# A change to a kernel

A Trainium2 kernel in raw Bass. Each change is traced through the code before it is run; then its result is given, and at the end why.

## The inputs

The reference program's inputs, by name, type and shape:

~~~text
x: float32 [4, 750, 128]
L0_tok_Wl: float32 [124, 128]
L0_tok_bl: float32 [124]
L0_tok_bias: float32 [128]
L0_tok_Wc: float32 [512, 128, 31]
L0_tok_bc: float32 [512]
L0_tok_W2: float32 [128, 512]
L0_tok_b2: float32 [128]
L0_attn_W_qkv: float32 [128, 192]
L0_attn_W_out: float32 [64, 128]
L0_attn_b_out: float32 [128]
L0_ffn_Wa: float32 [3, 160, 160]
L0_ffn_ba: float32 [3, 160]
L0_ffn_Ws: float32 [3, 160, 160]
L0_ffn_bs: float32 [3, 160]
L1_attn_k: float32 [8, 128, 60, 60]
L1_attn_v: float32 [8, 128, 60, 60]
L1_attn_w_qkvs: float32 [128, 128]
L1_attn_fc_w: float32 [128, 128]
L1_attn_fc_b: float32 [128]
L1_attn_gamma: float32 [128]
L1_attn_beta: float32 [128]
L1_ffn_router_w: float32 [64, 128]
L1_ffn_bias: float32 [64]
L1_ffn_shared_w_gate: float32 [2, 64, 128]
L1_ffn_shared_w_up: float32 [2, 64, 128]
L1_ffn_shared_w_down: float32 [2, 128, 64]
L1_ffn_w_gate: float32 [64, 64, 128]
L1_ffn_w_up: float32 [64, 64, 128]
L1_ffn_w_down: float32 [64, 128, 64]
~~~

## The kernel

This version passes the check below. Parts that the changes do not touch are left out, as marked.

~~~python
from contextlib import ExitStack, contextmanager
import numpy as np
import concourse.bass as bass
from concourse import mybir
F32 = mybir.dt.float32
F16 = mybir.dt.float16
ALU = mybir.AluOpType
ACT = mybir.ActivationFunctionType
AX = mybir.AxisListType.X
B, T_IN, C = 4, 750, 128
HEADS, TAPS = 4, 31
HID = 512
MC = HID // 128
T = T_IN - TAPS + 1
P = 120
R = T // P
HALF = T // 2
LEFT = (TAPS - 1) // 2
WT = 94
WIN = WT + TAPS - 1
NW = 8
GW = 4
TP = NW * WT
KEYS = 7200
KW = 128
KT = KEYS // KW
TAIL = KEYS - KT * KW
CH = 4 * KW
NCH = KEYS // CH
TILES = KT + 1
CHUNKS = NCH + 1
MAXIMA = NCH * R + 1
E, FF, TOPK = 64, 64, 6
CAP = int(B * T * TOPK * 2.0 / E)
PAIRS = E // 2
NSEQ = PAIRS + 1
MT = 480
NMC = B * T // MT
# ... lines 39 to 42 left out
X_SCALE = 16.0
# ... lines 44 to 63 left out
def layer_order(b):
    steps = side_steps(b)
    slots = 3 * MC * 4
    for i in range(slots):
        first, last = 2, slots
# ... lines 69 to 74 left out
        for kind, at, what, k in steps:
# ... lines 76 to 82 left out
PAIR_S = {x: n + 1 for n, x in enumerate([("transpose", 0), ("value", 0)] + [("score", r) for r in range(R)]
                                         + [("transpose", 1)])}
# ... lines 85 to 90 stand in the diff
    def link(self, ins):
        ins.then_inc(self.sem, 1)
# ... lines 93 to 105 stand in the diff
    def take(self, *shape, dtype=F32):
        n = int(np.prod(shape))
        words = n if dtype == F32 else (n + 1) // 2
        assert self.at + words <= self.words, (self.at + words, self.words)
        piece = self.tensor[:, self.at:self.at + words]
        self.at += words
        if dtype != F32:
            piece = piece.bitcast(dtype)[:, 0:n]
        if len(shape) == 2:
            piece = piece.rearrange("p (a b) -> p a b", a=shape[0])
        if len(shape) == 3:
            piece = piece.rearrange("p (a b c) -> p a b c", a=shape[0], b=shape[1])
        return piece
def tower(nc, d, out, stop_after=9):
    ctx = ExitStack()
    with ctx:
        def sb(name, shape, dt=F32):
            return ctx.enter_context(nc.sbuf_tensor(name, shape, dt))
        def sem(name):
            return ctx.enter_context(nc.semaphore(name))
        ps = ctx.enter_context(nc.psum_tensor("ps", [128, 8, 512], F32))
        h = sb("h", [P, B * R, C])
        xres = sb("xres", [P, B * R, C])
        gates = sb("gates", [128, B * T], F16)
        ident = sb("ident", [128, 128])
        ones = sb("ones", [128, 128])
        ones16 = sb("ones16", [128, 128], F16)
        causal = sb("causal", [P, P])
        before = sb("before", [P, P], F16)
# ... lines 135 to 137 left out
        rows = sb("rows", [P, 6, C])
        rw_sb = sb("rw_sb", [128, E])
        rb_sb = sb("rb_sb", [1, E])
        g0 = sb("g0", [128, 128])
        m0 = sb("m0", [128, 128])
        g1 = sb("g1", [128, 128])
        m1 = sb("m1", [128, 128])
        zrow = sb("zrow", [1, 512], F16)
        carry = sb("carry", [P, E])
        stats = sb("stats", [P, R, 6])
        mv = sb("mv", [P, R, 2])
        rstd = sb("rstd", [P, R])
# ... lines 150 to 152 left out
        idle = sb("idle", [P, 1])
# ... lines 154 to 156 left out
        den = sb("den", [P, R])
        rden = sb("rden", [P, R])
# ... lines 159 to 170 left out
        region_k.at = 0
# ... lines 172 to 175 left out
        q_hi = region_b.take(B, T, dtype=F16)
        q_lo = region_b.take(B, T, dtype=F16)
# ... lines 178 to 184 left out
        region_c = Region(sb("region_c", [128, 8060]), 8060)
# ... lines 186 to 188 left out
        wo_sb = region_c.take(128)[0:64]
        w1_sb = region_c.take(128)
# ... lines 191 to 197 stand in the diff
        prT = region_c.take(T)[0:P]
        at_c = region_c.at
        region_c.at = 0
        wc_f = [region_c.take(WPIECE) for _ in range(2)]
        region_c.at = 0
        p_hi = [region_c.take(T, dtype=F16) for _ in range(2)]
        p_lo = [region_c.take(T, dtype=F16) for _ in range(2)]
        region_c.at = at_c
# ... lines 206 to 224 left out
        region_c.at = at_c
# ... lines 226 to 228 left out
        vf_tail = region_c.take(TAIL)
        shift = [region_c.take(R, P, dtype=F16)[0:P] for _ in range(2)]
# ... lines 231 to 267 stand in the diff
        s = {n: sem(n) for n in names}
        s_wc = [sem(f"wc_in{u}") for u in range(2)]
# ... lines 270 to 274 left out
        def bank(n, parts=128):
            return ps[0:parts, n]
        def two(n, parts=128):
            return ps[0:parts, n:n + 2, 0:HALF]
        def halves(ap):
            return ap.rearrange("p (a b) -> p a b", a=2)
        def stage_end(eng, n):
            eng.drain()
            eng.sem_inc(s["stage"], 1)
            eng.wait_ge(s["stage"], 5 * n)
# ... lines 285 to 288 left out
        def taps_of(n):
            odd = 8 - n % 2
            piece = wc_f[n % 2][:, 0:(8 + odd) * 128].rearrange("p (t c) -> p t c", c=128)
# ... lines 292 to 297 stand in the diff
            (wq_sb, "WqT"), (wk_sb, "WkT"), (wv_sb, "WvT"), (wo_sb, "Wo"),
            (w1_sb, "W1"), (fc_sb, "fcT"), (bc_sb, "bc"), (w2_sb, "W2T"), (causal, "causal"),
            (before, "before"), (rw_sb, "rwT"), (rb_sb, "rb"),
# ... lines 301 to 306 left out
        def _(sp):
            sp.dma_start(xt, d["xT"][0]).then_inc(s["x_in"], 16)
            for dst, name in mix_loads:
                sp.dma_start(dst[:], d[name]).then_inc(s["mix_in"], 16)
            for dst, name in const_loads:
                sp.dma_start(dst[:], d[name]).then_inc(s["const_in"], 16)
            for n, name in enumerate(row_loads):
                sp.dma_start(rows[:, n, :], d[name].partition_broadcast(P)).then_inc(s["const_in"], 16)
# ... lines 315 to 360 left out
        def _(pool):
# ... lines 362 to 377 left out
            for n in range(2 * MC):
                m, half = divmod(n, 2)
# ... lines 380 to 392 left out
            def power_of_variance(n):
                pool.wait_ge(s["var_ready"], n)
                own.link(g.tensor_tensor(vare[:], mv[:, :, 1], eps[:], ALU.add))
                g.tensor_tensor(rstd[:], vare[:], power[:], ALU.pow).then_inc(s["rstd_ready"], 1)
# ... lines 397 to 399 left out
            for b in range(B):
# ... lines 401 to 410 left out
                def split(c2, u):
                    at = bass.ds(c2 * (2 * CH) + u * CH, CH)
                    pool.wait_ge(s_kf[u], 16 * ((NCH // 2) * b + c2 + 1))
                    pool.wait_ge(s["ones_ready"], 1)
                    own.link(g.tensor_copy(kh[:, at], kf[u]))
                    g.tensor_tensor(kl[:, at], kf[u], kh[:, at], ALU.subtract).then_inc(s["klo_ready"], 1)
                if b == 0:
                    for c in range(NCH):
                        for k, (what, r) in enumerate(ATTN_STEPS):
                            if what == "norm" and k // 2 == c - 1:
# ... lines 421 to 429 stand in the diff
                hi, lo = ((wg_hi, wg_lo), (wu_hi, wu_lo), (wd_hi, wd_lo))[n // NWP]
                pool.wait_ge(s_wf[n % 2], 16 * (n // 2 + 1))
                own.link(g.tensor_scalar(wf[n % 2], wf[n % 2], X_SCALE, None, ALU.mult))
# ... lines 433 to 441 stand in the diff
            def low_part(n, u):
                pool.wait_ge(s["a_hi_ready"], n + 1)
                g.tensor_tensor(a_lo[u], ac[u], a_hi[u], ALU.subtract).then_inc(s["a_lo_ready"], 1)
# ... lines 445 to 450 left out
        def _(act):
# ... lines 452 to 457 left out
            def mix(b, what, k):
# ... lines 459 to 465 left out
                elif what == "band":
                    act.wait_ge(s["shared_full"], SHARED[MIX, b, what, k])
                    a.activation(bandT, bank(SB, WIN)[:, 0:HEADS * WT], ACT.Copy).then_inc(s["shared_free"], 1)
                elif what == "split":
# ... lines 470 to 473 left out
                    a.activation(ys[b % 2][2][0], xsum, ACT.Copy).then_inc(s["y_hi_done"], 1)
            def attn(b, what, k):
                bk = attn_banks(b)
                if (what, k) in PAIR_S and what != "value":
                    if what == "score":
# ... lines 479 to 482 left out
                        if k >= 3:
                            last = a.activation(pr[:, HALF:(k + 1) * P], bank(bk + 1, P)[:, 0:(k - 2) * P],
# ... lines 485 to 491 stand in the diff
                    a.activation(halves(qg), two(bk + 2), ACT.Copy).then_inc(s["t_free"], 1)
                elif (what, k) == ("query", 1):
                    act.wait_ge(s["t_full"], NT * b + PAIR_T[what, k])
                    a.activation(halves(q_hi[:, b, :]), two(bk + 2), ACT.Copy).then_inc(s["q_hi_done"], 1)
# ... lines 496 to 501 left out
            def weights(n):
                m, half = divmod(n, 2)
# ... lines 504 to 532 left out
            def exponentials(b, t, u, parts=KW):
# ... lines 534 to 539 left out
                a.activation(halves(p_hi[u][0:parts]), st, ACT.Exp).then_inc(s["p_hi_ready"], 1)
                a.activation(st, st, ACT.Exp).then_inc(s["exp_sum"], 1)
            def values_high(b, c, parts=KW):
                n = CHUNKS * b + 1 + c
                act.wait_ge(s["vps_ready"], 2 + n + 1)
                if isinstance(c, int) and c < 0:
                    a.activation(v_hi[b % 2][0:TAIL, KT, 0:C], bank(5, TAIL)[:, 0:C], ACT.Copy
                                 ).then_inc(s["vh_ready"], 1)
                else:
# ... lines 549 to 554 stand in the diff
                    attn(B - 1, what, k)
                values_high(0, c)
            for b in range(B):
                exponentials(b, 0, 0)
# ... lines 559 to 585 stand in the diff
            def silu(n, u):
                act.wait_ge(s["gate_ps"], n + 1)
                act.wait_ge(s["up_free"], n + 1)
                a.activation(sg[u], bank(3 * u)[:, 0:MT], ACT.Silu, scale=1 / X_SCALE).then_inc(s["silu_done"], 1)
            def high_part(n, u):
                act.wait_ge(s["a_ready"], n + 1)
                act.wait_ge(s["down_done"], n + 1)
                a.activation(a_hi[u], ac[u], ACT.Copy).then_inc(s["a_hi_ready"], 1)
# ... lines 594 to 606 left out
        def _(dve):
# ... lines 608 to 645 left out
            def weights(n):
                m, half = divmod(n, 2)
# ... lines 648 to 666 left out
            def product_done(b, m, p):
                dve.wait_ge(s["prod_full"], 3 * (MC * b + m) + p + 1)
                if p == 0:
                    own.link(v.tensor_scalar(even_sb, bank(0)[:, 0:HALF + 1], 1 / W_SCALE, None, ALU.mult))
                    dve.sem_inc(s["prod_free"], 1)
                elif p == 1:
# ... lines 673 to 676 left out
                    dve.sem_inc(s["prod_free"], 1)
                    selu(b, m, 0, z_even)
                else:
                    own.link(v.scalar_tensor_tensor(out=z_odd, in0=bank(2)[:, 0:HALF], scalar=1 / W_SCALE,
                                                    in1=z_odd, op0=ALU.mult, op1=ALU.add))
                    dve.sem_inc(s["prod_free"], 1)
                    selu(b, m, 1, z_odd)
            def down(b, k):
                dve.wait_ge(s["shared_full"], SHARED[DOWN, b, "h", k])
                own.link(v.tensor_tensor(h[:, b * R + 3 * k:b * R + 3 * k + 3, :],
# ... lines 687 to 693 stand in the diff
                v.memset(idle[:], 0.0)
                for r in range(R):
# ... lines 696 to 706 stand in the diff
                if (what, k) == ("norm", 0):
                    layer_norm(xn, x, 3 * b + 1)
                    dve.sem_inc(s["xn_ready"], 1)
# ... lines 710 to 714 left out
                elif what == "score":
# ... lines 716 to 723 left out
                    dve.sem_inc(s["nmax_ready"], 1)
# ... lines 725 to 738 left out
                    dve.sem_inc(s["xn_ready"], 1)
# ... lines 740 to 766 left out
            def maximum_of(b, c, r):
                dve.wait_ge(s["mx_ps"], MAXIMA * b + 1 + R * c + r + 1)
                bk = 7 if b == 0 and r % 2 == 0 else 4
                v.tensor_reduce(mxk[:, r, bass.ds(c + 1, 1)], bank(bk, P), AX, ALU.max).then_inc(s["mx_free"], 1)
            def values_low(b, c):
                dve.wait_ge(s["vh_ready"], CHUNKS * b + 1 + c + 1)
                v.tensor_tensor(v_lo[b % 2][:, bass.ds(c * 4, 4), 0:C], bank(5).rearrange("p (t c) -> p t c", c=C),
                                v_hi[b % 2][:, bass.ds(c * 4, 4), 0:C], ALU.subtract).then_inc(s["vl_ready"], 1)
# ... lines 775 to 779 left out
            def prepare_tail(b):
                dve.wait_ge(s["vh_ready"], CHUNKS * b + 1)
                v.tensor_tensor(v_lo[b % 2][0:TAIL, KT, 0:C], bank(5, TAIL)[:, 0:C], v_hi[b % 2][0:TAIL, KT, 0:C],
                                ALU.subtract).then_inc(s["vl_ready"], 1)
                dve.wait_ge(s["mx_ps"], MAXIMA * b + 1)
                v.tensor_reduce(mxk[:, :, 0], bank(4, P)[:, 0:R * TAIL].rearrange("p (r k) -> p r k", r=R),
                                AX, ALU.max).then_inc(s["mx_free"], 1)
            def shifts(b):
                dve.wait_ge(s["mx_free"], 1 + MAXIMA * (b + 1))
                own.link(v.tensor_reduce(nm[:], mxk, AX, ALU.max, negate=True))
# ... lines 790 to 795 stand in the diff
                    maximum_of(0, c, r)
# ... lines 797 to 801 left out
            shifts(0)
# ... lines 803 to 816 stand in the diff
                    last = v.reciprocal(rden[:, r:r + 1], ps[0:P, 6 + r // 3, o + C:o + C + 1])
                own.link(last)
                for r in range(R):
                    o = (r % 3) * (C + 1)
                    x = xres[:, b * R + r, :]
                    last = v.scalar_tensor_tensor(out=x, in0=ps[0:P, 6 + r // 3, o:o + C],
# ... lines 823 to 883 stand in the diff
            def product(n, u, m):
# ... lines 885 to 890 left out
                dve.wait_ge(s["down_done"], n + 1)
# ... lines 892 to 898 stand in the diff
                own.link(v.scalar_tensor_tensor(out=ac[0], in0=sg[0], scalar=A_SCALE * 0.5 / X_SCALE,
                                                in1=bank(1)[:, 0:MT], op0=ALU.mult, op1=ALU.mult))
                dve.sem_inc(s["up_free"], 1)
                dve.sem_inc(s["a_ready"], 1)
# ... lines 903 to 909 left out
                dve.sem_inc(s["fin_ready"], 1)
        @block.tensor
        def _(pe):
            mm = nc.tensor.matmul
# ... lines 914 to 944 left out
            def attn(b, what, k):
                bk = attn_banks(b)
# ... lines 947 to 956 left out
                if what == "transpose":
                    pe.wait_ge(s["xn_ready"], 2 * b + k + 1)
                    src = xn if k == 0 else xres[:, b * R:(b + 1) * R, :]
                    for r in range(R):
                        last = nc.tensor.transpose(bank(bk + r // 3)[:, (r % 3) * P:(r % 3 + 1) * P], src[:, r, :],
                                                   ident[0:P, 0:P])
# ... lines 963 to 981 stand in the diff
                    for t in range(k + 1):
                        last = nc.tensor.transpose(bank(bk + 2 + t // 3, P)[:, (t % 3) * P:(t % 3 + 1) * P],
                                                   pr[:, t * P:(t + 1) * P], ident[0:P, 0:P])
# ... lines 985 to 1011 left out
            for n, (what, k) in enumerate(MIX_STEPS):
                mix(0, what, k)
                if n == 1:
# ... lines 1015 to 1018 left out
                    mm(bank(6)[:, 384:512], w1_sb, fc_sb, start=True, stop=True).then_inc(s["wprod_ps"], 1)
            pe.wait_ge(s["wprod_sb"], 1)
            for b in range(B):
                for m, p, quarter, steps in layer_order(b):
                    conv(b, m, p, quarter)
                    for kind, at, what, k in steps:
# ... lines 1025 to 1027 left out
                            attn(at, what, k)
                        if kind == DOWN:
# ... lines 1030 to 1040 stand in the diff
                for t in range(4):
                    last = mm(bank(5)[:, t * C:(t + 1) * C], vf[u][:, t * KW:(t + 1) * KW], m1[:],
                              start=True, stop=True)
                last.then_inc(s["vps_ready"], 1)
            def maximum_of(b, c2, u, r):
                pe.wait_ge(s["klo_ready"], 2 + CHUNKS * b + 2 * c2 + u + 2)
                pe.wait_ge(s["mx_free"], MAXIMA * b + 1 + R * (2 * c2 + u) + r + (b > 0))
                bk = 7 if b == 0 and r % 2 == 0 else 4
                mm(bank(bk, P), q_hi[:, b, r * P:(r + 1) * P], k_hi[b % 2][:, bass.ds(c2 * (2 * CH) + u * CH, CH)],
                   start=True, stop=True).then_inc(s["mx_ps"], 1)
            def prepare_tail(b):
                pe.wait_ge(s_tail, 32 * (b + 1))
                pe.wait_ge(s["vl_ready"], CHUNKS * b + 1)
                mm(bank(5, TAIL)[:, 0:C], vf_tail, m1[:], start=True, stop=True).then_inc(s["vps_ready"], 1)
                pe.wait_ge(s["klo_ready"], 2 + CHUNKS * b + 1)
# ... lines 1056 to 1060 left out
            def key_scores(b, t, u, parts=KW):
                first = isinstance(t, int) and t < 2
# ... lines 1063 to 1112 left out
            for b in range(B):
                pe.wait_ge(s["klo_ready"], 2 + CHUNKS * (b + 1))
                pe.wait_ge(s["vl_ready"], 1 + CHUNKS * (b + 1))
                pe.wait_ge(s["shift_ready"], b + 1)
                key_scores(b, 0, 0)
# ... lines 1118 to 1123 stand in the diff
                    for t in range(8):
                        if last and t == 7:
                            key_scores(b, KT, 0, TAIL)
                        else:
                            key_scores(b, 8 * i + t + 1, (t + 1) % 2)
                        u = t // 4
                        if b + 1 < B:
                            maximum_of(b + 1, i, u, (0, 2, 3, 5)[t % 4])
# ... lines 1132 to 1169 stand in the diff
            with pe.Fori(0, NMC) as c:
                xh, xl = x_hi[:, bass.ds(c * MT, MT)], x_lo[:, bass.ds(c * MT, MT)]
                gt = gates[:, bass.ds(c * MT, MT)]
# ... lines 1173 to 1218 left out
def _laid_out(i):
# ... lines 1220 to 1223 left out
    half = GW * WT
# ... lines 1225 to 1260 left out
    at = t + np.arange(TAPS) - LEFT
# ... lines 1262 to 1280 left out
~~~

## The check

Each version is built for the chip and then run in the instruction-level simulator with its race detector on. The run must end, and the outputs must be finite and agree with the reference within bounds. A version can fail by a data race, a semaphore race, a deadlock, NaN or inf, wrong values, a read of memory that it has not written, or a refusal by the build. The simulator fills memory that was never written with NaN and refuses most reads of bytes that still belong to an earlier tile. The race detector takes semaphore waits and drains, with what follows from them, as order. Queue order serves between TensorE's matmuls and transposes, except in the row-tile case below; on another engine it does not order a compute instruction's write after an earlier compute instruction's read, whatever the distance. It also counts as data races, when nothing orders them, two engines on one PSUM bank and 32-partition quadrant, reads included; two matmuls from different row tiles of one tiling mode into one bank and quadrant; and two Pool instructions in which different Q7 cores both read or both write the same 16 partitions, the cores being counted from each operand's start partition. A wait on an engine's compute instruction covers its earlier compute instructions. Most reads of SBUF or PSUM bytes last written under another tensor's name are refused, padding included.

## Change 1, to the kernel above

~~~diff
--- before.py
+++ after.py
@@ -85,6 +85,20 @@
 PAIR_T = {x: n + 1 for n, x in enumerate([("query", 0)] + [x for r in range(R) for x in (("turn", r), ("weigh", r))]
                                          + [("query", 1)])}
 NS, NT = len(PAIR_S), len(PAIR_T)
+EIGHTS = KEYS // KW // 8
+FIRST, LAST = 3, EIGHTS - 1
+POST_STEPS = [("dve", "sum", 0, 0), ("dve", "stats", 0, 0), ("dve", "gamma", 0, 2), ("dve", "beta", 0, 3),
+              ("dve", "add", 0, 4), ("dve", "stats", 1, 5), ("dve", "norm", 0, 6),
+              ("pe", "x", 0, 7), ("act", "x", 0, 8), ("pe", "x", 1, 11), ("act", "x", 1, 12), ("dve", "low", 0, 13),
+              ("pe", "logits", 0, 15), ("dve", "logits", 0, 16), ("act", "exp", 0, 17), ("dve", "exp", 0, 17),
+              ("dve", "top", 0, 18), ("dve", "choose", 0, 19), ("dve", "share", 0, 20),
+              ("pe", "place", 0, 23), ("dve", "place", 0, 23), ("dve", "gates", 0, 49),
+              ("pe", "gates", 0, 51), ("act", "gates", 0, 52), ("dve", "gates", 1, 53),
+              ("pe", "gates", 1, 55), ("act", "gates", 1, 56), ("dve", "gates", 2, 56)]
+POST_USE = {(what, k): n + 1 for n, (what, k) in enumerate((what, k) for e, what, k, _ in POST_STEPS if e == "pe")}
+NPOST = len(POST_USE)
+def post_steps(engine, slot=None):
+    return [(what, k) for e, what, k, at in POST_STEPS if e == engine and slot in (None, at)]
 class Order:
     def __init__(self, eng, sem):
         self.eng, self.sem, self.base, self.n = eng, sem, 0, 0
@@ -93,13 +107,13 @@
         self.n += 1
         self.eng.wait_ge(self.sem, self.base + self.n)
     @contextmanager
-    def loop(self, count, per):
-        before = self.base + self.n
-        with self.eng.Fori(0, count) as i:
+    def loop(self, first, end, per):
+        before = self.base + self.n - first * per
+        with self.eng.Fori(first, end) as i:
             self.base, self.n = before + i * per, 0
             yield i
             assert self.n == per, f"the body links {self.n} times, not {per}"
-        self.base, self.n = before + count * per, 0
+        self.base, self.n = before + end * per, 0
 class Region:
     def __init__(self, tensor, words):
         self.tensor, self.words, self.at = tensor, words, 0
@@ -191,7 +205,7 @@
         fc_sb = region_c.take(128)
         region_c.at = 0
         xn = region_c.take(R, C)[0:P]
-        xnT = region_c.take(T)
+        yT = region_c.take(T)
         qg = region_c.take(T)
         v0 = region_c.take(R, C)[0:P]
         pr = region_c.take(T)[0:P]
@@ -231,37 +245,40 @@
         mxk = region_c.take(R, CHUNKS)[0:P]
         region_c.at = at_c
         wf = [region_c.take(NSEQ * 128 // NWP) for _ in range(2)]
-        region_c.at = 0
-        region_c.take(R, C)
-        region_c.take(T)
-        hb = region_c.take(R, C)[0:P]
-        lg = region_c.take(R, E)[0:P]
+        region_c.at = 2 * T
+        xnT = region_c.take(T)
         probs = region_c.take(R, E + 2)[0:P]
         rep = region_c.take(R, E + 2)[0:P]
+        slot = rep
         top8 = region_c.take(R, 8)[0:P]
         top6 = region_c.take(R, 8)[0:P]
         msk = region_c.take(R, E, dtype=F16)[0:P]
         gate2 = region_c.take(R, 2 * E)[0:P]
-        slot = region_c.take(R, E)[0:P]
+        assert region_c.at <= at_c
+        router_end = region_c.at
+        region_c.at = region_c.words - T // 2
         g_tmp = region_c.take(T, dtype=F16)
         region_c.at = 0
+        ac = [region_c.take(MT) for _ in range(2)]
+        out_cm = region_c.take(MT)
+        assert region_c.at <= 2 * T
+        region_c.at = router_end
         sg = [region_c.take(MT) for _ in range(2)]
         su = [region_c.take(MT) for _ in range(2)]
-        ac = [region_c.take(MT) for _ in range(2)]
         a_hi = [region_c.take(MT, dtype=F16) for _ in range(2)]
         a_lo = [region_c.take(MT, dtype=F16) for _ in range(2)]
-        out_cm = region_c.take(MT)
         fin = region_c.take(MT // P, C)[0:P]
+        assert region_c.at <= region_c.words - T // 2
         band_dram = nc.dram_tensor("band_dram", [NW, WT, HEADS * WIN], F32).ap()
         names = """mix_in const_in ones_ready su_ready dve_own pool_own wprod_ps wprod_sb zero_ready zero_out
             x_in shifted exp_done w_ready band_written ysum_ready y_hi_done y_ready
             shared_full shared_free wc_hi_ready wc_lo_ready wc_sum wc_sum_hi wc_ready
             prod_full prod_free zneg_ready zexp_done z_ready h_ready
             s_full s_free t_full t_free nmax_ready xn_ready var_ready rstd_ready q_hi_done q_done
-            xT_ps xT_sb
+            post_full post_free
             klo_ready vps_ready vh_ready vl_ready mx_ps mx_free shift_ready
             st_ps p_hi_ready exp_sum lo_ready pv_done acc_ps acc_free wf_done
-            rl_ps rl_sh rl_exp pos_ps msk_ready gT_in gT_ps gT_hi gT_done x3_hi xm_done batch_done
+            shifted_logits logits_exp msk_ready gates_ready gates_hi
             gate_ps up_ps up_free silu_done a_ready a_hi_ready a_lo_ready down_done moe_ps
             out_cm_ready out_ps fin_ready fin_out
             stage""".split()
@@ -292,6 +309,10 @@
             return piece[:, 0:8], piece[:, 8:8 + odd]
         def attn_banks(b):
             return 4 if b + 1 < B else 0
+        def post_bank(b):
+            return 5
+        def first_eights(b):
+            return FIRST if b else 1
         SB = 3
         mix_loads = [(ident, "ident"), (wl_sb, "WlT"), (bl_sb, "bl"), (mask, "mask"), (tokb, "tok_bias")]
         const_loads = [
@@ -421,9 +442,15 @@
                                 power_of_variance(3 * (B - 1) + r + 1)
                         split(c // 2, c % 2)
                 else:
-                    with own.loop(NCH // 2, 2) as c2:
+                    for c in range(4):
+                        split(c // 2, c % 2)
+                        if b >= 2 and c % 2 == 0:
+                            power_of_variance(3 * B + 2 * (b - 2) + c // 2 + 1)
+                    with own.loop(2, NCH // 2, 2) as c2:
                         for u in range(2):
                             split(c2, u)
+            for n in range(2):
+                power_of_variance(3 * B + 2 * (B - 2) + n + 1)
             pool.wait_ge(s["acc_ps"], B - 1)
             for n in range(3 * NWP):
                 part = slice((n % NWP) * (NSEQ * 128 // NWP), (n % NWP + 1) * (NSEQ * 128 // NWP))
@@ -433,9 +460,8 @@
                 own.link(g.tensor_copy(hi[:, part], wf[n % 2]))
                 g.tensor_tensor(lo[:, part], wf[n % 2], hi[:, part], ALU.subtract).then_inc(s["wf_done"], 1)
             stage_end(pool, 1)
-            with own.loop(B, 2) as b:
-                for n in range(2):
-                    power_of_variance(3 * B + 2 * b + n + 1)
+            for n in range(2):
+                power_of_variance(3 * B + 2 * (B - 1) + n + 1)
             stage_end(pool, 2)
             if stop_after < 9:
                 return
@@ -485,7 +511,7 @@
                                                 ACT.Exp, bias=nm[:, k:k + 1], accum_out=sums[:, k, 1:2])
                     else:
                         act.wait_ge(s["s_full"], NS * b + PAIR_S[what, k])
-                        last = a.activation(halves(xnT), two(bk), ACT.Copy)
+                        last = a.activation(halves(yT), two(bk), ACT.Copy)
                     last.then_inc(s["s_free"], 1)
                 elif (what, k) == ("query", 0):
                     act.wait_ge(s["t_full"], NT * b + PAIR_T[what, k])
@@ -549,6 +575,20 @@
                     act.wait_ge(s["ones_ready"], 1)
                     a.activation(v_hi[b % 2][:, bass.ds(c * 4, 4), 0:C],
                                  bank(5).rearrange("p (t c) -> p t c", c=C), ACT.Copy).then_inc(s["vh_ready"], 1)
+            def post(b, what, k):
+                bk = post_bank(b)
+                half = slice(k * HALF, (k + 1) * HALF)
+                if what == "x":
+                    act.wait_ge(s["post_full"], NPOST * b + POST_USE[what, k])
+                    a.activation(xnT[:, half], bank(bk)[:, 0:HALF], ACT.Copy)
+                    a.activation(q_hi[:, b, half], bank(bk)[:, 0:HALF], ACT.Copy).then_inc(s["post_free"], 1)
+                elif what == "exp":
+                    act.wait_ge(s["shifted_logits"], b + 1)
+                    a.activation(probs[:, :, 0:E], probs[:, :, 0:E], ACT.Exp).then_inc(s["logits_exp"], 1)
+                elif what == "gates":
+                    act.wait_ge(s["post_full"], NPOST * b + POST_USE[what, k])
+                    a.activation(gates[0:E, b * T + k * HALF:b * T + (k + 1) * HALF], bank(bk, E)[:, 0:HALF], ACT.Copy)
+                    a.activation(g_tmp[E:128, half], ps[E:128, bk, 0:HALF], ACT.Copy).then_inc(s["gates_hi"], 1)
             values_high(0, -1)
             for c in range(NCH):
                 for what, k in ATTN_STEPS[2 * c:2 * c + 2]:
@@ -559,27 +599,27 @@
                 if b + 1 < B:
                     values_high(b + 1, -1)
                 exponentials(b, 1, 1)
-                def eight(i, ts):
+                def eight(i, ts=range(8)):
                     for t in ts:
                         exponentials(b, 8 * i + t, t % 2)
                         if t % 4 == 2 and b + 1 < B:
                             values_high(b + 1, 2 * i + t // 4)
+                        if b and isinstance(i, int):
+                            for what, k in post_steps("act", 8 * i + t):
+                                post(b - 1, what, k)
                 eight(0, range(2, 8))
-                with act.Fori(1, NCH // 2) as i:
-                    eight(i, range(8))
+                for i in range(1, first_eights(b)):
+                    eight(i)
+                with act.Fori(first_eights(b), LAST) as i:
+                    eight(i)
+                eight(LAST)
                 exponentials(b, KT, 0, TAIL)
+                if b:
+                    for what, k in post_steps("act", KT):
+                        post(b - 1, what, k)
             stage_end(act, 1)
-            with act.Fori(0, B) as b:
-                act.wait_ge(s["xT_ps"], b + 1)
-                a.activation(halves(xnT), two(0), ACT.Copy).then_inc(s["xT_sb"], 1)
-                act.wait_ge(s["rl_sh"], b + 1)
-                a.activation(probs[:, :, 0:E], lg, ACT.Exp).then_inc(s["rl_exp"], 1)
-                act.wait_ge(s["xT_sb"], b + 1)
-                a.activation(q_hi[:, b, :], xnT, ACT.Copy).then_inc(s["x3_hi"], 1)
-                act.wait_ge(s["gT_ps"], b + 1)
-                a.activation(halves(gates[0:E, bass.ds(b * T, T)]), two(2, E), ACT.Copy)
-                a.activation(halves(g_tmp[E:128]), ps[E:128, 2:4, 0:HALF], ACT.Copy
-                             ).then_inc(s["gT_hi"], 1)
+            for what, k in post_steps("act"):
+                post(B - 1, what, k)
             stage_end(act, 2)
             if stop_after < 9:
                 return
@@ -687,7 +727,7 @@
                                          bank(SB, P)[:, 0:3 * C].rearrange("p (r c) -> p r c", c=C),
                                          rows[:, 0:1, :].broadcast_to((P, 3, C)), ALU.add))
                 dve.sem_inc(s["shared_free"], 1)
-            def layer_norm(dst, src, n):
+            def statistics(src, n):
                 for r in range(R):
                     last = v.bn_stats(stats[:, r, :], src[:, r, :])
                 own.link(last)
@@ -696,11 +736,15 @@
                     last = v.bn_aggr(mv[:, r, :], stats[:, r, :])
                 last.then_inc(s["var_ready"], 1)
                 dve.wait_ge(s["var_ready"], n)
+            def normalise(dst, src, n):
                 dve.wait_ge(s["rstd_ready"], n)
                 for r in range(R):
                     last = v.tensor_scalar(dst[:, r, :], src[:, r, :], mv[:, r, 0:1], rstd[:, r:r + 1],
                                            ALU.subtract, ALU.mult)
                 own.link(last)
+            def layer_norm(dst, src, n):
+                statistics(src, n)
+                normalise(dst, src, n)
             def attn(b, what, k):
                 bk = attn_banks(b)
                 x = h[:, b * R:(b + 1) * R, :]
@@ -790,6 +834,88 @@
                 for r in range(R):
                     last = v.tensor_scalar(shift[b % 2][:, r, :], ident[0:P, 0:P], nm[:, r:r + 1], None, ALU.mult)
                 last.then_inc(s["shift_ready"], 1)
+            def post(b, what, k):
+                bk = post_bank(b)
+                x, y = xres[:, b * R:(b + 1) * R, :], h[:, b * R:(b + 1) * R, :]
+                if what == "sum":
+                    dve.wait_ge(s["acc_free"], b + 1)
+                    own.link(v.tensor_tensor(x, x, rows[:, 2:3, :].broadcast_to((P, R, C)), ALU.add))
+                elif what == "stats":
+                    statistics(x if k == 0 else y, 3 * B + 2 * b + k + 1)
+                elif what == "gamma":
+                    for r in range(R):
+                        last = v.scalar_tensor_tensor(out=x[:, r, :], in0=x[:, r, :], scalar=mv[:, r, 0:1],
+                                                      in1=rows[:, 3, :], op0=ALU.subtract, op1=ALU.mult)
+                    own.link(last)
+                elif what == "beta":
+                    dve.wait_ge(s["rstd_ready"], 3 * B + 2 * b + 1)
+                    for r in range(R):
+                        last = v.scalar_tensor_tensor(out=x[:, r, :], in0=x[:, r, :], scalar=rstd[:, r:r + 1],
+                                                      in1=rows[:, 4, :], op0=ALU.mult, op1=ALU.add)
+                    own.link(last)
+                elif what == "add":
+                    own.link(v.tensor_tensor(y, y, x, ALU.add))
+                elif what == "norm":
+                    normalise(x, y, 3 * B + 2 * b + 2)
+                    dve.sem_inc(s["xn_ready"], 1)
+                elif what == "low":
+                    dve.wait_ge(s["post_free"], NPOST * b + POST_USE["x", 1])
+                    own.link(v.tensor_tensor(q_lo[:, b, :], xnT, q_hi[:, b, :], ALU.subtract))
+                elif what == "logits":
+                    dve.wait_ge(s["post_full"], NPOST * b + POST_USE[what, k])
+                    logits = bank(bk, P)[:, 0:R * E].rearrange("p (r e) -> p r e", e=E)
+                    own.link(v.tensor_reduce(den[:], logits, AX, ALU.max))
+                    own.link(v.tensor_tensor(probs[:, :, 0:E], logits, den[:].unsqueeze(2).broadcast_to((P, R, E)),
+                                             ALU.subtract))
+                    dve.sem_inc(s["post_free"], 1)
+                    dve.sem_inc(s["shifted_logits"], 1)
+                    v.memset(probs[:, :, E:E + 2], -1.0)
+                    v.memset(top6, -1.0)
+                elif what == "exp":
+                    dve.wait_ge(s["logits_exp"], b + 1)
+                    own.link(v.tensor_reduce(den[:], probs[:, :, 0:E], AX, ALU.add))
+                    own.link(v.reciprocal(rden[:], den[:]))
+                    own.link(v.tensor_tensor(probs[:, :, 0:E], probs[:, :, 0:E],
+                                             rden[:].unsqueeze(2).broadcast_to((P, R, E)), ALU.mult))
+                elif what == "top":
+                    v.memset(idle[:], 0.0)
+                    for r in range(R):
+                        last = v.max(top8[:, r, :], probs[:, r, 0:E])
+                    own.link(last)
+                    own.link(v.tensor_copy(top6[:, :, 0:TOPK], top8[:, :, 0:TOPK]))
+                elif what == "choose":
+                    v.memset(idle[:], 0.0)
+                    for r in range(R):
+                        last = v.match_replace(rep[:, r, :], top6[:, r, :], probs[:, r, :], -2.0)
+                    own.link(last)
+                    own.link(v.tensor_scalar(msk, rep[:, :, 0:E], -1.5, None, ALU.is_lt))
+                    dve.sem_inc(s["msk_ready"], 1)
+                elif what == "share":
+                    own.link(v.tensor_reduce(den[:], top8[:, :, 0:TOPK], AX, ALU.add))
+                    own.link(v.tensor_scalar(den[:], den[:], 1e-9, None, ALU.add))
+                    own.link(v.reciprocal(rden[:], den[:]))
+                    own.link(v.tensor_tensor(probs[:, :, 0:E], probs[:, :, 0:E], msk, ALU.mult))
+                    own.link(v.tensor_tensor(probs[:, :, 0:E], probs[:, :, 0:E],
+                                             rden[:].unsqueeze(2).broadcast_to((P, R, E)), ALU.mult))
+                elif what == "place":
+                    dve.wait_ge(s["post_full"], NPOST * b + POST_USE[what, k])
+                    own.link(v.tensor_tensor(slot[:, :, 0:E], bank(bk, P)[:, 0:R * E].rearrange("p (r e) -> p r e", e=E),
+                                             carry[:].unsqueeze(1).broadcast_to((P, R, E)), ALU.add))
+                    v.tensor_scalar(slot[:, :, 0:E], slot[:, :, 0:E], float(CAP), X_SCALE, ALU.is_lt, ALU.mult)
+                    own.link(v.tensor_tensor(carry[:], carry[:], bank(bk, P)[:, R * E:R * E + E], ALU.add))
+                    dve.sem_inc(s["post_free"], 1)
+                elif (what, k) == ("gates", 0):
+                    for n in range(2):
+                        last = v.tensor_tensor(gate2[:, :, n * E:(n + 1) * E], slot[:, :, 0:E], probs[:, :, 0:E],
+                                               ALU.mult)
+                    own.link(last)
+                    dve.sem_inc(s["gates_ready"], 1)
+                elif what == "gates":
+                    half = slice((k - 1) * HALF, k * HALF)
+                    dve.wait_ge(s["gates_hi"], 2 * b + k)
+                    own.link(v.tensor_tensor(gates[E:128, b * T + (k - 1) * HALF:b * T + k * HALF],
+                                             ps[E:128, bk, 0:HALF], g_tmp[E:128, half], ALU.subtract))
+                    dve.sem_inc(s["post_free"], 1)
             prepare_tail(0)
             for c in range(NCH):
                 for r in range(3):
@@ -803,14 +929,25 @@
             for b in range(B):
                 if b + 1 < B:
                     prepare_tail(b + 1)
-                with dve.Fori(0, NCH // 2) as i:
+                def eight(i):
                     for t in range(8):
                         low_part(b, 8 * i + t, t % 2)
                         if b + 1 < B:
                             prepare(b + 1, 2 * i + t // 4, t % 4)
+                        if b and isinstance(i, int):
+                            for what, k in post_steps("dve", 8 * i + t):
+                                post(b - 1, what, k)
+                for i in range(first_eights(b)):
+                    eight(i)
+                with dve.Fori(first_eights(b), LAST) as i:
+                    eight(i)
+                eight(LAST)
                 if b + 1 < B:
                     shifts(b + 1)
                 low_part(b, KT, 0, TAIL)
+                if b:
+                    for what, k in post_steps("dve", KT):
+                        post(b - 1, what, k)
                 dve.wait_ge(s["acc_ps"], b + 1)
                 for r in range(R):
                     o = (r % 3) * (C + 1)
@@ -823,61 +960,8 @@
                                                   scalar=rden[:, r:r + 1], in1=x, op0=ALU.mult, op1=ALU.add)
                 last.then_inc(s["acc_free"], 1)
             stage_end(dve, 1)
-            f_links = 28
-            with own.loop(B, f_links) as b:
-                at = bass.ds(b * R, R)
-                own.link(v.tensor_copy(hb, xres[:, at, :]))
-                own.link(v.tensor_tensor(hb, hb, rows[:, 2:3, :].broadcast_to((P, R, C)), ALU.add))
-                layer_norm(xn, hb, 3 * B + 2 * b + 1)
-                own.link(v.tensor_tensor(xn, xn, rows[:, 3:4, :].broadcast_to((P, R, C)), ALU.mult))
-                own.link(v.tensor_tensor(xn, xn, rows[:, 4:5, :].broadcast_to((P, R, C)), ALU.add))
-                own.link(v.tensor_tensor(hb, xn, h[:, at, :], ALU.add))
-                layer_norm(xn, hb, 3 * B + 2 * b + 2)
-                dve.sem_inc(s["xn_ready"], 1)
-                own.link(v.tensor_copy(h[:, at, :], hb))
-                dve.wait_ge(s["rl_ps"], b + 1)
-                rl = bank(4, P)[:, 0:R * E].rearrange("p (r e) -> p r e", e=E)
-                own.link(v.tensor_reduce(den[:], rl, AX, ALU.max))
-                v.tensor_tensor(lg, rl, den[:].unsqueeze(2).broadcast_to((P, R, E)), ALU.subtract
-                                ).then_inc(s["rl_sh"], 1)
-                v.memset(probs[:, :, E:E + 2], -1.0)
-                v.memset(top6, -1.0)
-                dve.wait_ge(s["rl_exp"], b + 1)
-                own.link(v.tensor_reduce(den[:], probs[:, :, 0:E], AX, ALU.add))
-                own.link(v.reciprocal(rden[:], den[:]))
-                own.link(v.tensor_tensor(probs[:, :, 0:E], probs[:, :, 0:E],
-                                         rden[:].unsqueeze(2).broadcast_to((P, R, E)), ALU.mult))
-                v.memset(idle[:], 0.0)
-                for r in range(R):
-                    last = v.max(top8[:, r, :], probs[:, r, 0:E])
-                own.link(last)
-                own.link(v.tensor_copy(top6[:, :, 0:TOPK], top8[:, :, 0:TOPK]))
-                v.memset(idle[:], 0.0)
-                for r in range(R):
-                    last = v.match_replace(rep[:, r, :], top6[:, r, :], probs[:, r, :], -2.0)
-                own.link(last)
-                own.link(v.tensor_scalar(msk, rep[:, :, 0:E], -1.5, None, ALU.is_lt))
-                dve.sem_inc(s["msk_ready"], 1)
-                own.link(v.tensor_reduce(den[:], top8[:, :, 0:TOPK], AX, ALU.add))
-                own.link(v.tensor_scalar(den[:], den[:], 1e-9, None, ALU.add))
-                own.link(v.reciprocal(rden[:], den[:]))
-                own.link(v.tensor_tensor(probs[:, :, 0:E], probs[:, :, 0:E], msk, ALU.mult))
-                dve.wait_ge(s["pos_ps"], b + 1)
-                own.link(v.tensor_tensor(slot, bank(5, P)[:, 0:R * E].rearrange("p (r e) -> p r e", e=E),
-                                         carry[:].unsqueeze(1).broadcast_to((P, R, E)), ALU.add))
-                v.tensor_scalar(slot, slot, float(CAP), X_SCALE, ALU.is_lt, ALU.mult)
-                own.link(v.tensor_tensor(carry[:], carry[:], bank(5, P)[:, R * E:R * E + E], ALU.add))
-                own.link(v.tensor_tensor(slot, slot, probs[:, :, 0:E], ALU.mult))
-                rb = rden[:].unsqueeze(2).broadcast_to((P, R, E))
-                v.tensor_tensor(gate2[:, :, 0:E], slot, rb, ALU.mult)
-                own.link(v.tensor_tensor(gate2[:, :, E:2 * E], slot, rb, ALU.mult))
-                dve.sem_inc(s["gT_in"], 1)
-                dve.wait_ge(s["x3_hi"], b + 1)
-                own.link(v.tensor_tensor(q_lo[:, b, :], xnT, q_hi[:, b, :], ALU.subtract))
-                dve.wait_ge(s["gT_hi"], b + 1)
-                own.link(v.tensor_tensor(halves(gates[E:128, bass.ds(b * T, T)]), ps[E:128, 2:4, 0:HALF],
-                                         halves(g_tmp[E:128]), ALU.subtract))
-                dve.sem_inc(s["batch_done"], 1)
+            for what, k in post_steps("dve"):
+                post(B - 1, what, k)
             stage_end(dve, 2)
             if stop_after < 9:
                 return
@@ -892,7 +976,7 @@
                 v.tensor_tensor(ac[u], su[u], bank(3 * u + 2)[:, 0:MT], ALU.mult).then_inc(s["a_ready"], 1)
                 dve.wait_ge(s["a_ready"], n + 1)
                 dve.sem_inc(s["up_free"], 1)
-            with own.loop(NMC, 2) as c:
+            with own.loop(0, NMC, 2) as c:
                 n0 = NSEQ * c
                 dve.wait_ge(s["silu_done"], n0 + 1)
                 dve.wait_ge(s["up_ps"], n0 + 1)
@@ -963,19 +1047,19 @@
                 elif what == "query":
                     pe.wait_ge(s["s_free"], NS * b + PAIR_S["transpose", k])
                     for u in range(2):
-                        last = mm(bank(bk + 2 + u)[:, 0:HALF], (g0, g1)[k][:], xnT[:, u * HALF:(u + 1) * HALF],
+                        last = mm(bank(bk + 2 + u)[:, 0:HALF], (g0, g1)[k][:], yT[:, u * HALF:(u + 1) * HALF],
                                   start=True, stop=True)
                 elif what == "value":
                     for r in range(R):
-                        last = mm(bank(bk + r // 3, P)[:, (r % 3) * C:(r % 3 + 1) * C], xnT[:, r * P:(r + 1) * P],
+                        last = mm(bank(bk + r // 3, P)[:, (r % 3) * C:(r % 3 + 1) * C], yT[:, r * P:(r + 1) * P],
                                   m0[:], start=True, stop=True)
                 elif what == "score":
                     pe.wait_ge(s["t_free"], NT * b + PAIR_T["query", 0])
                     q = qg[:, k * P:(k + 1) * P]
-                    last = mm(bank(bk, P)[:, 0:min(k + 1, 3) * P], q, xnT[:, 0:min(k + 1, 3) * P],
+                    last = mm(bank(bk, P)[:, 0:min(k + 1, 3) * P], q, yT[:, 0:min(k + 1, 3) * P],
                               start=True, stop=True)
                     if k >= 3:
-                        last = mm(bank(bk + 1, P)[:, 0:(k - 2) * P], q, xnT[:, HALF:(k + 1) * P],
+                        last = mm(bank(bk + 1, P)[:, 0:(k - 2) * P], q, yT[:, HALF:(k + 1) * P],
                                   start=True, stop=True)
                 elif what == "turn":
                     pe.wait_ge(s["s_free"], NS * b + PAIR_S["score", k])
@@ -1030,11 +1114,35 @@
                             down(at, k)
             for k in range(2):
                 down(B - 1, k)
-            def transposes():
-                for r in range(R):
-                    last = nc.tensor.transpose(bank(r // 3)[:, (r % 3) * P:(r % 3 + 1) * P], xn[:, r, :],
-                                               ident[0:P, 0:P])
-                last.then_inc(s["xT_ps"], 1)
+            def post(b, what, k):
+                bk = post_bank(b)
+                n = NPOST * b + POST_USE[what, k]
+                if n > 1:
+                    pe.wait_ge(s["post_free"], n - 1)
+                if what == "x":
+                    pe.wait_ge(s["xn_ready"], 2 * B + b + 1)
+                    for r in range(3):
+                        last = nc.tensor.transpose(bank(bk)[:, r * P:(r + 1) * P], xres[:, b * R + 3 * k + r, :],
+                                                   ident[0:P, 0:P])
+                elif what == "logits":
+                    for r in range(R):
+                        o = bank(bk, P)[:, r * E:(r + 1) * E]
+                        mm(o, xnT[:, r * P:(r + 1) * P], rw_sb[:], start=True, stop=False)
+                        last = mm(o, ones[0:1, 0:P], rb_sb[:], start=False, stop=True)
+                elif what == "place":
+                    pe.wait_ge(s["msk_ready"], b + 1)
+                    for r in range(R + 1):
+                        o = bank(bk, P)[:, r * E:(r + 1) * E]
+                        for t in range(min(r + 1, R)):
+                            w = before if t == r else ones16[0:P, 0:P]
+                            last = mm(o, w[:] if t == r else w, msk[:, t, :], start=(t == 0),
+                                      stop=(t == min(r, R - 1)))
+                elif what == "gates":
+                    pe.wait_ge(s["gates_ready"], b + 1)
+                    for r in range(3):
+                        last = nc.tensor.transpose(bank(bk)[:, r * P:(r + 1) * P], gate2[:, 3 * k + r, :],
+                                                   ident[0:P, 0:P])
+                last.then_inc(s["post_full"], 1)
             def project(b, c2, u):
                 pe.wait_ge(s_vf[u], 16 * ((NCH // 2) * b + c2 + 1))
                 pe.wait_ge(s["vl_ready"], CHUNKS * b + 2 * c2 + u + 2)
@@ -1118,6 +1226,8 @@
                 if b:
                     pe.wait_ge(s["acc_free"], b)
                 zero_sums(True)
+                if b > 1:
+                    pe.wait_ge(s["post_free"], NPOST * (b - 1))
                 if b + 1 < B:
                     prepare_tail(b + 1)
                 def eight(i, last):
@@ -1132,38 +1242,31 @@
                         weigh(b, 8 * i + t, t % 2)
                         if b + 1 < B:
                             if t % 4 == 1:
+                                if b and isinstance(i, int):
+                                    used = NPOST * (b - 1) + len([n for n in range(8 * i + t) for _ in
+                                                                  post_steps("pe", n)])
+                                    if used:
+                                        pe.wait_ge(s["post_free"], used)
                                 project(b + 1, i, u)
                             elif t % 4 != 3:
                                 maximum_of(b + 1, i, u, (1, None, 4)[t % 4])
-                eight(0, False)
-                with pe.Fori(1, NCH // 2 - 1) as i:
+                        if b and isinstance(i, int):
+                            for what, k in post_steps("pe", 8 * i + t):
+                                if b + 1 < B:
+                                    pe.wait_ge(s["vl_ready"], CHUNKS * (b + 1) + 2 * i + u + 3)
+                                post(b - 1, what, k)
+                for i in range(first_eights(b)):
                     eight(i, False)
-                eight(NCH // 2 - 1, True)
+                if b:
+                    pe.wait_ge(s["post_free"], NPOST * (b - 1) + POST_USE["place", 0])
+                with pe.Fori(first_eights(b), LAST) as i:
+                    eight(i, False)
+                eight(LAST, True)
                 weigh(b, KT, 0, TAIL)
                 zero_sums(False).then_inc(s["acc_ps"], 1)
             stage_end(pe, 1)
-            with pe.Fori(0, B) as b:
-                pe.wait_ge(s["xn_ready"], 2 * B + b + 1)
-                transposes()
-                pe.wait_ge(s["xT_sb"], b + 1)
-                for r in range(R):
-                    o = bank(4, P)[:, r * E:(r + 1) * E]
-                    mm(o, xnT[:, r * P:(r + 1) * P], rw_sb[:], start=True, stop=False)
-                    last = mm(o, ones[0:1, 0:P], rb_sb[:], start=False, stop=True)
-                last.then_inc(s["rl_ps"], 1)
-                pe.wait_ge(s["msk_ready"], b + 1)
-                for r in range(R + 1):
-                    o = bank(5, P)[:, r * E:(r + 1) * E]
-                    for t in range(min(r + 1, R)):
-                        w = before if t == r else ones16[0:P, 0:P]
-                        last = mm(o, w[:] if t == r else w, msk[:, t, :], start=(t == 0), stop=(t == min(r, R - 1)))
-                last.then_inc(s["pos_ps"], 1)
-                pe.wait_ge(s["gT_in"], b + 1)
-                for r in range(R):
-                    last = nc.tensor.transpose(bank(2 + r // 3)[:, (r % 3) * P:(r % 3 + 1) * P], gate2[:, r, :],
-                                               ident[0:P, 0:P])
-                last.then_inc(s["gT_ps"], 1)
-                pe.wait_ge(s["batch_done"], b + 1)
+            for what, k in post_steps("pe"):
+                post(B - 1, what, k)
             stage_end(pe, 2)
             if stop_after < 9:
                 return
~~~

### Trace

1. Hunks in order.
- Module: `EIGHTS = 7200//128//8 = 7`, `FIRST = 3`, `LAST = 6`, `POST_STEPS`, six PE uses (`NPOST = 6`).
- `Order.loop(first, end, per)`.
- `region_c`: old `xnT` becomes `yT`; a new `xnT` and router buffers at word 2T; `slot = rep`; `g_tmp` at the end; expert buffers move.
- Semaphores: `post_full`, `post_free`, `shifted_logits`, `logits_exp`, `gates_ready`, `gates_hi` replace the old router set.
- Pool: `power_of_variance` among the splits.
- ACT, DVE, PE: a `post` body through bank 5; key loops partly unrolled; router loops removed.

2. `Order.loop`. Pool `loop(2, 7, 2)`: `before = base + n - 4`. At i=2 the base is the current count, at i=6 it is plus 8, and after the loop `before + 14`, which is plus 10 for five trips of two links. `loop(0, NMC, 2)` is as before. The DVE `Fori` bodies make no `post` call, because `isinstance(i, int)` is false there, so no new link is repeated with a fixed count.

3. Space in `region_c`. T=720. `p_hi`, `p_lo` take four times 360 words: 0..1440. `xnT` 1440..2160, `probs` to 2556, `rep` to 2952, `top8` 3000, `top6` 3048, `msk` 3240, `gate2` 4008. `at_c` after `prT` is 768+720+720+768+720+720 = 4416, so the assert holds. `sg` and `su` run to 5928, `a_hi`, `a_lo` to 6888, `fin` to 7400, below 8060-360 = 7700; `ac` and `out_cm` end at exactly 1440.
Does `g_tmp` (7700..8060) meet the streaming buffers? Two each of key and value chunks (2048), tails, `shift` (720) and `mxk` (90) come to about 7340; lines 226 to 228 are left out, so this rests on the visible sizes. `wf` with 4224/NWP words twice has to fit 8060, so NWP is at least 3 and it ends at or before 7232.

4. Are the attention buffers under the new ones finished? `qg`, `v0`, `pr`, `prT` serve `attn(B - 1)`, which precedes key batch 0. The first router write is in key batch 1, on ACT after `post_full`, on DVE after `post_full` too; PE's earlier reads are covered by that later PE instruction.

5. Variance counts. `attn` uses 3B. Pool batch 2 runs beside PE batch 1, so it serves `post(0)` with 3B+1 and 3B+2; batch 3 serves `post(1)`; the added pair after the loop serves `post(2)`; stage 2 serves `post(3)` with 3B+7, 3B+8.
Can Pool stall the splits that DVE needs first? In batch 2 the order is split 0, power, split 1, split 2, power, split 3. The second power awaits DVE slot 5 of batch 1, which needs maxima of chunks 0 and 1 only; both splits are ahead of it. Slot 3 needs the first power, behind only split 0. No cycle.
`mv` reuse: "beta" waits `rstd_ready` before the second `statistics` overwrites `mv`, and "gamma" ends in `own.link`. `vare` is rewritten only after a `var_ready` that follows that wait.

6. `post_free` order: x0 by ACT (1), x1 by ACT (2), logits (3), place (4), gates halves (5, 6) by DVE. PE waits `n - 1` before every use, so only one increment is outstanding, and two incrementing engines cannot be confused. DVE "low" waits for 2; both ACT copies of both halves precede that.

7. Bank 5 shared with `project`. Post slots on PE are 7, 11, 15, 23, 51, 55, all t%4=3, after the chunk's project at t%4=1. Slot 7 in batch 1: `vl_ready >= 15*2 + 0 + 1 + 3` = 34. Before chunk 1 `project` waits for 30+0+1+2 = 33, so 34 is chunk 1 consumed. Slot 9's project has `used = 1`; slot 13, 2; slot 17, 3. Before the `Fori` over 3..5 PE waits for use 4, so the symbolic trips need no post wait. Slot 49: 4; slot 53: 5. `prepare_tail` for b=2 is behind `post_free >= 6`. At b=3 no projection runs, and the batch-start wait `1 + CHUNKS * (b + 1)` closes the value reads. No two engines share the bank unordered.

8. Deadlock at the tight slots. Slot 23: PE "place" awaits `vl_ready` from DVE's `prepare`, which stands before DVE's own `post` in that slot. Slot 53: PE's project awaits DVE "gates 1" of slot 53. DVE needs `lo` inputs of 53, the maximum PE issues before `weigh(53)`, and `gates_hi` from ACT slot 52. Would `prepare` at t%4=1 need that project? Values go through ACT only at t%4=2, so it cannot; lines 775 to 779, the maxima placement, are left out. Slot 55 awaits 45-style total `15*(b+1)+16`, the last chunk, made on DVE by slot 55. The tail post on ACT follows `exponentials(b, KT, ...)`, on DVE `low_part`.

9. Reuse across batches. `xnT`: DVE's read in "low" is linked before `post_free` 6, which PE awaits before the next x0, whose `post_full` ACT awaits. `g_tmp`, `gate2`, `msk` close along the same chain. `den` and `rden`: the attention normalisation ends in `acc_free`, awaited by "sum".

10. Values. (x-mean)*gamma then *rstd+beta equals the old form; `h` receives the residual sum in place, as the old `hb` copy did. `xres` receives the normalised row, read by the transposes after `xn_ready >= 2B+b+1`. `rep` as `slot`: `msk` is computed and linked before "place" overwrites it. "place" leaves the `tensor_scalar` unlinked, but the following link on `carry` covers it. Gate = slot*probs with `rden` already applied; the same product.

11. Operands. Transposes give [128,120] three at a time, 360 columns; "place" uses 448 columns of 512. GpSimd touches no PSUM. The Trainium skill's PSUM page says a `first_mm` clears only bits in the bank's written quadrants: logits groups follow each other and finish before the next begins, so no partial sum is lost. Partition 64 starts match for `gates`, `ps` and `g_tmp`.

12. Early reads of constants. `rw_sb`, `rb_sb`, `before` and `rows` share `const_in` with weights used earlier; PE's exact wait and `carry`'s initial write stand in left-out lines, so nothing is concluded against them.

13. Weighing: no fault was followed to a failure. The riskiest access is `post` in bank 5 between projections; `pe.wait_ge(s["vl_ready"], ...+ 3)` and the `used` wait close both directions. The forecast is a pass, with remaining risk in unseen buffer extents.

Verdict before the run: it passes the check (chance of passing: 77 in 100).

### Result

The version passed the check.

## Why change 1 passed

A near version failed with a data race:

~~~text
RaceCondition: Single-core race (core 0)
READ(xres) without proper synchronization with prior op WRITE(xres) which is DVE instruction #1610, but this READ is only synchronized with DVE instructions through #1609.
Prior Instruction I-5679 : DVE TensorScalarPtr wait:S[dve_own]>=437 out=[dt.float32@xres_set+1536:[[3072, 120], [1, 128]]] in=[dt.float32@ps_set+3072:[[4096, 120], [1, 128]], dt.float32@rden_set:[[6, 120], [1, 1]], dt.float32@xres_set+1536:[[3072, 120], [1, 128]]] op0=AluOpType.mult reverse0=False op1=AluOpType.add reverse1=False apply_transpose=False is_tensor_scalar_addr=False is_scalar_tensor_tensor=True is_tensor_tensor_scan=False negate_second_output=False 
[cut]
~~~

From that version to this one:

~~~diff
--- before.py
+++ after.py
@@ -839,4 +839,5 @@
                 x, y = xres[:, b * R:(b + 1) * R, :], h[:, b * R:(b + 1) * R, :]
                 if what == "sum":
+                    dve.wait_ge(s["acc_free"], b + 1)
                     own.link(v.tensor_tensor(x, x, rows[:, 2:3, :].broadcast_to((P, R, C)), ALU.add))
                 elif what == "stats":
~~~

The place most easily broken is the handover of `xres` inside DVE. The attention normalisation writes `xres` with six `scalar_tensor_tensor` instructions and signals only `last.then_inc(s["acc_free"], 1)`, with no `own.link`. One batch later `post(b - 1, "sum", 0)` reads those rows on the same engine. `dve.wait_ge(s["acc_free"], b + 1)` orders the read; a wait on the last of the six covers the earlier five.

The near version lacks only that wait. Its message names a write at `xres_set+1536`, which is 12 rows of 128: batch 2, r = 0, the first of the six. The cover reaches #1609, just short of #1610. The reader is likely the "sum" of batch 2, run in key batch 3, since the message prints no second instruction.

Batches 0 and 1 likely escaped without the line: DVE's `prepare_tail(b + 1)` waits for `mx_ps` from PE, which had already waited for `acc_free`. In key batch 3 no `prepare_tail` runs, and `key_scores(b, 0, 0)` stands before PE's `acc_free` wait. If that reader is right, the message shows the rule: a read needs synchronisation with its own engine's earlier write. The Trainium skill's Vector engine page agrees, having measured stale same-engine reads on trn2 despite the pipeline drain.

The trace in hindsight. The forecast was right. Step 9 came nearest: "the attention normalisation ends in `acc_free`, awaited by "sum"" names the deciding wait, but for `den` and `rden`. No step asks who orders the `xres` write before "sum" reads it, and step 13 ranks bank 5 as riskiest.

The recount agrees: 4008 and 4416 words, 34 against 33 on `vl_ready`, six uses of bank 5, 448 columns.

Steps 3, 8 and 12 rested partly on left-out lines: the streaming buffers' extents, the placement of maxima, and the constants with the first write of `carry`. The pass settles those doubts for the simulator only.

To carry over. When a stage moves from behind a barrier into a loop, check each same-engine read of a buffer whose last writers only increment a semaphore, and check the last batch separately, where waits that covered it indirectly through other engines no longer run.
